# DLRM tower: top-MLP chain split into per-chunk and per-half steps, transpose groups regrouped, and the prologue and per-tile fills rescheduled across engines

A Trainium2 kernel in raw Bass, reviewed for correctness before it was run.

## The reference

~~~python
import numpy as np
import jax
import jax.numpy as jnp
def _softmax(x, axis=-1):
    return jax.nn.softmax(x, axis=axis)
def _gelu(x):
    return jax.nn.gelu(x, approximate=True)
def _silu(x):
    return jax.nn.silu(x)
def _sigmoid(x):
    return jax.nn.sigmoid(x)
def _layernorm(x, axis=-1, eps=1e-05):
    m = jnp.mean(x, axis=axis, keepdims=True)
    v = jnp.var(x, axis=axis, keepdims=True)
    return (x - m) / jnp.sqrt(v + eps)
def _scatter_add(tgt, idx, src, axis=0):
    return tgt.at[idx].add(src)
def _segment_sum(src, seg, n):
    return jax.ops.segment_sum(src, seg, n)
kernel_name = 'mk_dlrm_tower_d1_rec_r8_d8a952'
def setup_inputs(seed: int=0):
    np.random.seed(seed)
    _w = jnp.asarray
    def _rec_inputs():
        import jax
        import jax.numpy as jnp
        _tk = jax.random.key(seed)
        ids = jnp.stack([jax.random.randint(jax.random.fold_in(_tk, 200 + f), (512,), 0, v, jnp.int32) for f, v in enumerate([1250, 12500, 12500, 1000, 1250, 1250, 1250, 1250, 125000, 12500, 1250, 1250, 12500, 1250, 12500, 1000, 1000, 12500, 12500, 1000, 12500, 1250, 1000, 1250, 1250, 1250])], axis=1)
        tbl_0 = 0.05 * jax.random.normal(jax.random.fold_in(_tk, 500 + 0), (1250, 128), jnp.float32)
        tbl_1 = 0.05 * jax.random.normal(jax.random.fold_in(_tk, 500 + 1), (12500, 128), jnp.float32)
        tbl_2 = 0.05 * jax.random.normal(jax.random.fold_in(_tk, 500 + 2), (12500, 128), jnp.float32)
        tbl_3 = 0.05 * jax.random.normal(jax.random.fold_in(_tk, 500 + 3), (1000, 128), jnp.float32)
        tbl_4 = 0.05 * jax.random.normal(jax.random.fold_in(_tk, 500 + 4), (1250, 128), jnp.float32)
        tbl_5 = 0.05 * jax.random.normal(jax.random.fold_in(_tk, 500 + 5), (1250, 128), jnp.float32)
        tbl_6 = 0.05 * jax.random.normal(jax.random.fold_in(_tk, 500 + 6), (1250, 128), jnp.float32)
        tbl_7 = 0.05 * jax.random.normal(jax.random.fold_in(_tk, 500 + 7), (1250, 128), jnp.float32)
        tbl_8 = 0.05 * jax.random.normal(jax.random.fold_in(_tk, 500 + 8), (125000, 128), jnp.float32)
        tbl_9 = 0.05 * jax.random.normal(jax.random.fold_in(_tk, 500 + 9), (12500, 128), jnp.float32)
        tbl_10 = 0.05 * jax.random.normal(jax.random.fold_in(_tk, 500 + 10), (1250, 128), jnp.float32)
        tbl_11 = 0.05 * jax.random.normal(jax.random.fold_in(_tk, 500 + 11), (1250, 128), jnp.float32)
        tbl_12 = 0.05 * jax.random.normal(jax.random.fold_in(_tk, 500 + 12), (12500, 128), jnp.float32)
        tbl_13 = 0.05 * jax.random.normal(jax.random.fold_in(_tk, 500 + 13), (1250, 128), jnp.float32)
        tbl_14 = 0.05 * jax.random.normal(jax.random.fold_in(_tk, 500 + 14), (12500, 128), jnp.float32)
        tbl_15 = 0.05 * jax.random.normal(jax.random.fold_in(_tk, 500 + 15), (1000, 128), jnp.float32)
        tbl_16 = 0.05 * jax.random.normal(jax.random.fold_in(_tk, 500 + 16), (1000, 128), jnp.float32)
        tbl_17 = 0.05 * jax.random.normal(jax.random.fold_in(_tk, 500 + 17), (12500, 128), jnp.float32)
        tbl_18 = 0.05 * jax.random.normal(jax.random.fold_in(_tk, 500 + 18), (12500, 128), jnp.float32)
        tbl_19 = 0.05 * jax.random.normal(jax.random.fold_in(_tk, 500 + 19), (1000, 128), jnp.float32)
        tbl_20 = 0.05 * jax.random.normal(jax.random.fold_in(_tk, 500 + 20), (12500, 128), jnp.float32)
        tbl_21 = 0.05 * jax.random.normal(jax.random.fold_in(_tk, 500 + 21), (1250, 128), jnp.float32)
        tbl_22 = 0.05 * jax.random.normal(jax.random.fold_in(_tk, 500 + 22), (1000, 128), jnp.float32)
        tbl_23 = 0.05 * jax.random.normal(jax.random.fold_in(_tk, 500 + 23), (1250, 128), jnp.float32)
        tbl_24 = 0.05 * jax.random.normal(jax.random.fold_in(_tk, 500 + 24), (1250, 128), jnp.float32)
        tbl_25 = 0.05 * jax.random.normal(jax.random.fold_in(_tk, 500 + 25), (1250, 128), jnp.float32)
        _rk = jax.random.fold_in(_tk, 7)
        r_dense_features = -0.000520686 + 1.00062 * jax.random.normal(jax.random.fold_in(_rk, 101), (512, 128), jnp.float32)
        W_top1 = 0.0405887 * jax.random.normal(jax.random.fold_in(_tk, 801), (607, 512), jnp.float32)
        W_top2 = 0.0441942 * jax.random.normal(jax.random.fold_in(_tk, 802), (512, 256), jnp.float32)
        W_top3 = 0.0625 * jax.random.normal(jax.random.fold_in(_tk, 803), (256, 1), jnp.float32)
        b_top1 = jnp.zeros((512,), jnp.float32)
        b_top2 = jnp.zeros((256,), jnp.float32)
        return (r_dense_features, ids, tbl_0, tbl_1, tbl_2, tbl_3, tbl_4, tbl_5, tbl_6, tbl_7, tbl_8, tbl_9, tbl_10, tbl_11, tbl_12, tbl_13, tbl_14, tbl_15, tbl_16, tbl_17, tbl_18, tbl_19, tbl_20, tbl_21, tbl_22, tbl_23, tbl_24, tbl_25, W_top1, b_top1, W_top2, b_top2, W_top3)
    r_dense_features, ids, tbl_0, tbl_1, tbl_2, tbl_3, tbl_4, tbl_5, tbl_6, tbl_7, tbl_8, tbl_9, tbl_10, tbl_11, tbl_12, tbl_13, tbl_14, tbl_15, tbl_16, tbl_17, tbl_18, tbl_19, tbl_20, tbl_21, tbl_22, tbl_23, tbl_24, tbl_25, W_top1, b_top1, W_top2, b_top2, W_top3 = _rec_inputs()
    def _L0_rec_setup():
        import jax, jax.numpy as jnp
        import numpy as np
        NUM_SPARSE = 26
        EMBED_DIM = 128
        BATCH = 2048
        key = jax.random.key(seed)
        k1, k2 = jax.random.split(key)
        dense_features = jax.random.normal(k1, (BATCH, EMBED_DIM), dtype=jnp.float32)
        sparse_features = jax.random.normal(k2, (BATCH, NUM_SPARSE, EMBED_DIM), dtype=jnp.float32)
        return {'dense_features': dense_features, 'sparse_features': sparse_features}
    _L0_rec_all = _L0_rec_setup()
    _L0_rec_in = {k: v for k, v in _L0_rec_all.items() if k in ()}
    del _L0_rec_all
    return {'r_dense_features': r_dense_features, 'ids': ids, 'tbl_0': tbl_0, 'tbl_1': tbl_1, 'tbl_2': tbl_2, 'tbl_3': tbl_3, 'tbl_4': tbl_4, 'tbl_5': tbl_5, 'tbl_6': tbl_6, 'tbl_7': tbl_7, 'tbl_8': tbl_8, 'tbl_9': tbl_9, 'tbl_10': tbl_10, 'tbl_11': tbl_11, 'tbl_12': tbl_12, 'tbl_13': tbl_13, 'tbl_14': tbl_14, 'tbl_15': tbl_15, 'tbl_16': tbl_16, 'tbl_17': tbl_17, 'tbl_18': tbl_18, 'tbl_19': tbl_19, 'tbl_20': tbl_20, 'tbl_21': tbl_21, 'tbl_22': tbl_22, 'tbl_23': tbl_23, 'tbl_24': tbl_24, 'tbl_25': tbl_25, 'W_top1': W_top1, 'b_top1': b_top1, 'W_top2': W_top2, 'b_top2': b_top2, 'W_top3': W_top3}
def reference(r_dense_features, ids, tbl_0, tbl_1, tbl_2, tbl_3, tbl_4, tbl_5, tbl_6, tbl_7, tbl_8, tbl_9, tbl_10, tbl_11, tbl_12, tbl_13, tbl_14, tbl_15, tbl_16, tbl_17, tbl_18, tbl_19, tbl_20, tbl_21, tbl_22, tbl_23, tbl_24, tbl_25, W_top1, b_top1, W_top2, b_top2, W_top3):
    import jax
    import jax.numpy as jnp
    def _L0_rec_ref(dense_features, sparse_features):
        import jax, jax.numpy as jnp
        import numpy as np
        NUM_SPARSE = 26
        EMBED_DIM = 128
        BATCH = 2048
        F = NUM_SPARSE + 1
        combined = jnp.concatenate([dense_features[:, None, :], sparse_features], axis=1)
        interactions = jnp.einsum('bfd,bgd->bfg', combined, combined)
        iu, ju = jnp.triu_indices(F, k=1)
        interactions_flat = interactions[:, iu, ju]
        return jnp.concatenate([dense_features, interactions_flat], axis=1)
    e = jnp.stack([tbl_0[ids[:, 0]], tbl_1[ids[:, 1]], tbl_2[ids[:, 2]], tbl_3[ids[:, 3]], tbl_4[ids[:, 4]], tbl_5[ids[:, 5]], tbl_6[ids[:, 6]], tbl_7[ids[:, 7]], tbl_8[ids[:, 8]], tbl_9[ids[:, 9]], tbl_10[ids[:, 10]], tbl_11[ids[:, 11]], tbl_12[ids[:, 12]], tbl_13[ids[:, 13]], tbl_14[ids[:, 14]], tbl_15[ids[:, 15]], tbl_16[ids[:, 16]], tbl_17[ids[:, 17]], tbl_18[ids[:, 18]], tbl_19[ids[:, 19]], tbl_20[ids[:, 20]], tbl_21[ids[:, 21]], tbl_22[ids[:, 22]], tbl_23[ids[:, 23]], tbl_24[ids[:, 24]], tbl_25[ids[:, 25]]], axis=1)
    z = _L0_rec_ref(r_dense_features, e)
    z = z.reshape(z.shape[0], -1)
    h = jnp.concatenate([z, r_dense_features], axis=1)
    h = jnp.maximum(h @ W_top1 + b_top1, 0.0)
    h = jnp.maximum(h @ W_top2 + b_top2, 0.0)
    y = h @ W_top3
    return y
_drawn_inputs = setup_inputs
def setup_inputs(seed=0):
    import zlib
    import numpy as np
    out = dict(_drawn_inputs(seed))
    spreads = {'b_top1': (0.0, 0.1), 'b_top2': (0.0, 0.1)}
    factors = {}
    for name, (base, spread) in spreads.items():
        noise = np.random.default_rng([zlib.crc32(name.encode()), seed]).standard_normal(out[name].shape)
        drawn = base * np.exp(spread * noise) if base else spread * noise
        out[name] = jnp.asarray(drawn.astype(out[name].dtype))
    for name, factor in factors.items():
        out[name] = (out[name] * factor).astype(out[name].dtype)
    return out
~~~

## The kernel before

This version passed the check below.

~~~python
import numpy as np
import concourse.bass as bass
from concourse import mybir
from contextlib import ExitStack
TABLE_ROWS = [1250, 12500, 12500, 1000, 1250, 1250, 1250, 1250, 125000, 12500, 1250, 1250, 12500, 1250, 12500,
              1000, 1000, 12500, 12500, 1000, 12500, 1250, 1000, 1250, 1250, 1250]
TABLES = len(TABLE_ROWS)
FEATS = TABLES + 1
DIM = 128
BATCH = 512
ROWS = 128
TILES = BATCH // ROWS
H1, H2 = 512, 256
PAIRS = FEATS * (FEATS - 1) // 2
LOOKED_UP = [3, 15, 16, 19, 22, 0, 4]
GATHERED = [n for n in range(TABLES) if n not in LOOKED_UP]
NL, NGA = len(LOOKED_UP), len(GATHERED)
ORDER = [n + 1 for n in LOOKED_UP] + [0] + [n + 1 for n in GATHERED]
DENSE = NL
SHIFTS = FEATS // 2
CHUNKS = 3
CHUNK_F = FEATS // CHUNKS
CHUNK = CHUNK_F * SHIFTS
LP = 125
LP_MAIN = 120
def pair_rows():
    iu, ju = np.triu_indices(FEATS, k=1)
    row = {(int(a), int(b)): n for n, (a, b) in enumerate(zip(iu, ju))}
    rows = []
    for f in range(FEATS):
        for k in range(1, SHIFTS + 1):
            a, b = ORDER[f], ORDER[(f + k) % FEATS]
            rows.append(row[min(a, b), max(a, b)])
    return rows
def build(nc, dense, ids_gather, ids_lookup, tables, w_dense, w_pairs, b1, w2, b2, w3, out):
    fp32 = mybir.dt.float32
    fp32r = mybir.dt.float32r
    i32 = mybir.dt.int32
    ALU = mybir.AluOpType
    ACT = mybir.ActivationFunctionType
    Q = 32
    QUADS = ROWS // Q
    FIRST = DENSE
    GROUP = 4
    GROUPS = [list(range(g, min(g + GROUP, FEATS))) for g in range(FIRST, FEATS, GROUP)]
    NG = len(GROUPS)
    NG_DVE = (NG + 1) // 2
    NG_ACT = NG // 2
    K1 = H1 // 128
    WRAPPED = FEATS + SHIFTS
    COUNTS = [TABLE_ROWS[n] // LP for n in LOOKED_UP]
    CMAX = max(COUNTS)
    assert all(c * LP == TABLE_ROWS[n] for c, n in zip(COUNTS, LOOKED_UP))
    ctx = ExitStack()
    with ctx:
        def sb(name, shape, dt=fp32):
            return ctx.enter_context(nc.sbuf_tensor(name, shape, dt))
        def ps(name, shape, dt=fp32):
            return ctx.enter_context(nc.psum_tensor(name, shape, dt))
        def sem(name):
            return ctx.enter_context(nc.semaphore(name))
        identity = sb("identity", [128, 128])
        row_of = {c: sb(f"row_of{c}", [LP, c]) for c in sorted(set(COUNTS))}
        ids_all = sb("ids_all", [ROWS, TILES * NGA], i32)
        ids_now = sb("ids_now", [ROWS, 2, NGA], i32)
        w_dense_2 = sb("w_dense_2", [DIM, 2, H1])
        w_dense_sum = sb("w_dense_sum", [DIM, H1])
        w_pairs_sb = sb("w_pairs_sb", [CHUNK + 1, CHUNKS, H1])
        w2_sb = sb("w2_sb", [128, K1, H2])
        b2_sb = sb("b2_sb", [ROWS, H2])
        w3_sb = sb("w3_sb", [ROWS, H2])
        ids_wide = sb("ids_wide", [LP, NL, BATCH], i32)
        table = [sb(f"table{i}", [LP, COUNTS[i], DIM]) for i in range(NL)]
        table_high = [sb(f"table_high{i}", [LP, CMAX, DIM], fp32r) for i in range(2)]
        table_low = [sb(f"table_low{i}", [LP, CMAX, DIM], fp32r) for i in range(2)]
        one_hot = [sb(f"one_hot{i}", [LP, CMAX, BATCH], fp32r) for i in range(2)]
        looked_up = sb("looked_up", [DIM, NL, BATCH])
        rows = sb("rows", [ROWS, FEATS - FIRST, DIM])
        cols = sb("cols", [DIM, FEATS, ROWS])
        inter = sb("inter", [ROWS, WRAPPED * 32])
        packed = sb("packed", [ROWS, PAIRS])
        pairs = sb("pairs", [CHUNK + 1, CHUNKS, ROWS])
        h1 = sb("h1", [ROWS, H1])
        h1_cols = sb("h1_cols", [128, K1, ROWS])
        h2 = sb("h2", [ROWS, H2])
        h2_w3 = sb("h2_w3", [ROWS, H2])
        y = sb("y", [ROWS, 1])
        ps_cols = [ps(f"ps_cols{i}", [DIM, GROUP, ROWS]) for i in range(2)]
        ps_gram = ps("ps_gram", [128, 2, 512])
        ps_pairs = ps("ps_pairs", [128, CHUNKS, ROWS])
        ps_h1 = ps("ps_h1", [ROWS, H1])
        ps_h1_cols = ps("ps_h1_cols", [128, K1, ROWS])
        ps_h2 = ps("ps_h2", [ROWS, H2])
        ps_lookup = [ps_h1, ps_h1_cols]
        ids_loaded = sem("ids_loaded")
        ids_copied = sem("ids_copied")
        table_loaded = [sem(f"table_loaded{i}") for i in range(NL)]
        weights_loaded = sem("weights_loaded")
        dense_loaded = sem("dense_loaded")
        group_gathered = [sem(f"group_gathered{g}") for g in range(NG)]
        groups_begun = sem("groups_begun")
        identity_zeroed = sem("identity_zeroed")
        identity_ready = sem("identity_ready")
        row_of_ready = sem("row_of_ready")
        ones_ready = sem("ones_ready")
        gram_pads_ready = sem("gram_pads_ready")
        w_dense_ready = sem("w_dense_ready")
        high_ready = sem("high_ready")
        low_ready = sem("low_ready")
        one_hot_ready = sem("one_hot_ready")
        lookup_summed = sem("lookup_summed")
        lookup_copied = sem("lookup_copied")
        group_transposed = sem("group_transposed")
        cols_ready_dve = sem("cols_ready_dve")
        cols_ready_act = sem("cols_ready_act")
        looked_up_in_cols = sem("looked_up_in_cols")
        gram_ready = sem("gram_ready")
        inter_ready = sem("inter_ready")
        packed_ready = sem("packed_ready")
        pairs_transposed = sem("pairs_transposed")
        pairs_ready = sem("pairs_ready")
        h1_summed = sem("h1_summed")
        h1_ready = sem("h1_ready")
        h1_transposed = sem("h1_transposed")
        h1_cols_ready = sem("h1_cols_ready")
        h2_summed = sem("h2_summed")
        h2_biased = sem("h2_biased")
        y_ready = sem("y_ready")
        y_free = sem("y_free")
        out_stored = sem("out_stored")
        inter_at = inter[:, 0:1]
        inter_pairs = bass.AP(inter_at.tensor, inter_at.offset + 32,
                              [list(inter_at.ap[0]), [33, FEATS], [32, SHIFTS]])
        block = ctx.enter_context(nc.Block())
        @block.sync
        def _(sp):
            sp.dma_start(ids_all[:, :], ids_gather).then_inc(ids_loaded, 16)
            for i in range(NL):
                c = COUNTS[i]
                sp.dma_start(ids_wide[:, i, :], ids_lookup[i:i + 1, :].to_broadcast([LP, BATCH]))\
                  .then_inc(table_loaded[i], 16)
                sp.dma_start(table[i][0:LP_MAIN, :, :],
                             tables[LOOKED_UP[i]][0:c * LP_MAIN, :].rearrange("(p c) d -> p c d", c=c))\
                  .then_inc(table_loaded[i], 16)
                sp.dma_start(table[i][LP_MAIN:LP, :, :],
                             tables[LOOKED_UP[i]][c * LP_MAIN:, :].rearrange("(p c) d -> p c d", c=c))\
                  .then_inc(table_loaded[i], 16)
                if i == 0:
                    sp.dma_start(rows[:, 0, :], dense[0:ROWS, :]).then_inc(dense_loaded, 16)
            sp.dma_start(w_dense_2[:, :, :], w_dense.rearrange("(a p) n -> p a n", a=2)).then_inc(weights_loaded, 16)
            sp.dma_start(w_pairs_sb[0:CHUNK, :, :],
                         w_pairs.rearrange("(c p) n -> p c n", c=CHUNKS)).then_inc(weights_loaded, 16)
            sp.dma_start(w_pairs_sb[CHUNK:CHUNK + 1, CHUNKS - 1, :],
                         b1.rearrange("(a n) -> a n", a=1)).then_inc(weights_loaded, 16)
            sp.dma_start(w2_sb[:, :, :], w2.rearrange("(c p) n -> p c n", c=K1)).then_inc(weights_loaded, 16)
            sp.dma_start(b2_sb[:, :], b2.rearrange("(a n) -> a n", a=1).to_broadcast([ROWS, H2]))\
              .then_inc(weights_loaded, 16)
            sp.dma_start(w3_sb[:, :], w3.rearrange("n a -> a n").to_broadcast([ROWS, H2]))\
              .then_inc(weights_loaded, 16)
            sp.sem_inc(y_free, 1)
            with sp.Fori(0, TILES - 1) as t:
                sp.wait_ge(group_transposed, NG * (t + 1) + 1)
                sp.dma_start(rows[:, 0, :], dense[bass.ds((t + 1) * ROWS, ROWS), :]).then_inc(dense_loaded, 16)
                sp.wait_ge(y_ready, t + 1)
                sp.dma_start(out[bass.ds(t * ROWS, ROWS), :], y[:, :]).then_inc(out_stored, 16)
                sp.wait_ge(out_stored, 16 * (t + 1))
                sp.sem_inc(y_free, 1)
            sp.wait_ge(y_ready, TILES)
            sp.dma_start(out[(TILES - 1) * ROWS:, :], y[:, :]).then_inc(out_stored, 16)
            sp.wait_ge(out_stored, 16 * TILES)
        @block.gpsimd
        def _(pool):
            nc.gpsimd.memset(identity[:, :], 0.0).then_inc(identity_zeroed, 1)
            pool.wait_ge(identity_zeroed, 1)
            nc.gpsimd.affine_select(out=identity[:, :], in_=identity[:, :], compare_op=ALU.not_equal, fill=1.0,
                                    base=0, pattern=[[-1, 128]], channel_multiplier=1).then_inc(identity_ready, 1)
            for c, t in row_of.items():
                nc.gpsimd.iota(t[:, :], pattern=[[1, c]], base=0, channel_multiplier=c,
                               allow_small_or_imprecise_dtypes=True).then_inc(row_of_ready, 1)
            pool.wait_ge(ids_loaded, 16)
            with pool.Fori(0, TILES // 2) as turn:
                for half in range(2):
                    t = turn * 2 + half
                    nc.gpsimd.tensor_copy(ids_now[:, half, :], ids_all[:, bass.ds(t * NGA, NGA)])\
                      .then_inc(ids_copied, 1)
                    pool.wait_ge(ids_copied, t + 1)
                    pool.sem_inc(groups_begun, 1)
                    for g, feats in enumerate(GROUPS):
                        pool.wait_ge(group_transposed, NG * t + g + 1)
                        pool.sem_inc(groups_begun, 1)
                        for f in feats:
                            if f == DENSE:
                                continue
                            n = f - DENSE - 1
                            nc.gpsimd.indirect_dma_start(
                                out=rows[:, f - FIRST, :], out_offset=None, in_=tables[GATHERED[n]][:, :],
                                in_offset=bass.IndirectOffsetOnAxis(ap=ids_now[:, half, n:n + 1], axis=0),
                            ).then_inc(group_gathered[g], 16)
        @block.tensor
        def _(pe):
            def look_up(i):
                pe.wait_ge(high_ready, i + 1)
                pe.wait_ge(low_ready, i + 1)
                if i >= 2:
                    pe.wait_ge(lookup_copied, i - 1)
                for c in range(COUNTS[i]):
                    pe.wait_ge(one_hot_ready, sum(COUNTS[:i]) + c + 1)
                    for part in (table_high, table_low):
                        last = nc.tensor.matmul(ps_lookup[i % 2][:, :] if i % 2 == 0 else
                                                ps_h1_cols[:, :, :].rearrange("p c n -> p (c n)"),
                                                part[i % 2][:, c, :], one_hot[i % 2][:, c, :],
                                                start=c == 0 and part is table_high,
                                                stop=c == COUNTS[i] - 1 and part is table_low)
                last.then_inc(lookup_summed, 1)
            def transpose_group(g, t):
                feats = GROUPS[g]
                if g == 0:
                    pe.wait_ge(dense_loaded, 16 * (t + 1))
                    pe.wait_ge(group_gathered[g], 16 * (len(feats) - 1) * (t + 1))
                else:
                    pe.wait_ge(group_gathered[g], 16 * len(feats) * (t + 1))
                copied, to_tile = ((cols_ready_dve, NG_DVE), (cols_ready_act, NG_ACT))[g % 2]
                if g >= 2 or not isinstance(t, int):
                    pe.wait_ge(copied, to_tile * t + g // 2)
                for i, f in enumerate(feats):
                    last = nc.tensor.transpose(ps_cols[g % 2][:, i, :], rows[:, f - FIRST, :], identity[:, :])
                last.then_inc(group_transposed, 1)
            def gram(t):
                pe.wait_ge(cols_ready_dve, NG_DVE * (t + 1))
                pe.wait_ge(cols_ready_act, NG_ACT * (t + 1))
                pe.wait_ge(looked_up_in_cols, t + 1)
                for q in range(Q):
                    at = q % (Q // 2) * FEATS
                    for j in range(QUADS):
                        p = Q * j + q
                        last = nc.tensor.matmul(ps_gram[32 * j:32 * j + FEATS, q // (Q // 2), at:at + FEATS],
                                                cols[:, :, p], cols[:, :, p], start=True, stop=True,
                                                tile_position=(0, 32 * j))
                last.then_inc(gram_ready, 1)
            def layers(t, fill):
                nc.tensor.matmul(ps_h1[:, :], cols[:, DENSE, :], w_dense_sum[:, :], start=True, stop=False)
                fill(0)
                pe.wait_ge(packed_ready, t + 1)
                for c in range(CHUNKS):
                    last = nc.tensor.transpose(ps_pairs[0:CHUNK, c, :], packed[:, CHUNK * c:CHUNK * (c + 1)],
                                               identity[:, :])
                last.then_inc(pairs_transposed, 1)
                fill(1)
                pe.wait_ge(pairs_ready, t + 1)
                for c in range(CHUNKS):
                    k = CHUNK + (c == CHUNKS - 1)
                    last = nc.tensor.matmul(ps_h1[:, :], pairs[0:k, c, :], w_pairs_sb[0:k, c, :],
                                            start=False, stop=c == CHUNKS - 1)
                last.then_inc(h1_summed, 1)
                fill(2)
                pe.wait_ge(h1_ready, t + 1)
                for c in range(K1):
                    last = nc.tensor.transpose(ps_h1_cols[:, c, :], h1[:, 128 * c:128 * (c + 1)], identity[:, :])
                last.then_inc(h1_transposed, 1)
                fill(3)
                pe.wait_ge(h1_cols_ready, t + 1)
                for c in range(K1):
                    last = nc.tensor.matmul(ps_h2[:, :], h1_cols[:, c, :], w2_sb[:, c, :],
                                            start=c == 0, stop=c == K1 - 1)
                last.then_inc(h2_summed, 1)
            pe.wait_ge(identity_ready, 1)
            pe.sem_inc(group_transposed, NG)
            for n in range(max(NG, NL)):
                if n < NL:
                    look_up(n)
                if n < NG:
                    transpose_group(n, 0)
            pe.wait_ge(gram_pads_ready, 1)
            pe.wait_ge(w_dense_ready, 1)
            pe.wait_ge(lookup_copied, NL)
            with pe.Fori(0, TILES - 1) as t:
                gram(t)
                layers(t, lambda n: [transpose_group(g, t + 1) for g in range(NG) if min(g, 3) == n])
            gram(TILES - 1)
            layers(TILES - 1, lambda n: None)
        @block.scalar
        def _(act):
            def copy_group(g, t):
                act.wait_ge(group_transposed, NG * (t + 1) + g + 1)
                nc.scalar.activation(cols[:, GROUPS[g][0]:GROUPS[g][-1] + 1, :],
                                     ps_cols[1][:, 0:len(GROUPS[g]), :], ACT.Copy).then_inc(cols_ready_act, 1)
            def copy_lookup(i):
                act.wait_ge(lookup_summed, i + 1)
                src = ps_h1[:, :] if i % 2 == 0 else ps_h1_cols[:, :, :].rearrange("p c n -> p (c n)")
                nc.scalar.activation(looked_up[:, i, :], src, ACT.Copy).then_inc(lookup_copied, 1)
            def place_looked_up(t):
                at = t * ROWS
                src = looked_up[:, :, bass.ds(at, ROWS)] if not isinstance(t, int) else looked_up[:, :, at:at + ROWS]
                nc.scalar.activation(cols[:, 0:NL, :], src, ACT.Copy).then_inc(looked_up_in_cols, 1)
            def layers(t, fill):
                act.wait_ge(inter_ready, 2 * (t + 1))
                nc.scalar.activation(packed[:, :].rearrange("p (f k) -> p f k", k=SHIFTS), inter_pairs, ACT.Copy)\
                  .then_inc(packed_ready, 1)
                act.wait_ge(pairs_transposed, t + 1)
                nc.scalar.activation(pairs[0:CHUNK, :, :], ps_pairs[0:CHUNK, :, :], ACT.Copy).then_inc(pairs_ready, 1)
                fill(1)
                act.wait_ge(h1_summed, t + 1)
                nc.scalar.activation(h1[:, :], ps_h1[:, :], ACT.Relu).then_inc(h1_ready, 1)
                fill(2)
                act.wait_ge(h1_transposed, t + 1)
                nc.scalar.activation(h1_cols[:, :, :], ps_h1_cols[:, :, :], ACT.Copy).then_inc(h1_cols_ready, 1)
                fill(3)
            for n in range(max(NG, NL) + 1):
                if n < NL:
                    act.wait_ge(table_loaded[n], 48)
                    if n >= 2:
                        act.wait_ge(lookup_summed, n - 1)
                    nc.scalar.activation(table_high[n % 2][:, 0:COUNTS[n], :], table[n][:, :, :], ACT.Copy)\
                      .then_inc(high_ready, 1)
                if 1 <= n <= NL:
                    copy_lookup(n - 1)
                if n >= 1 and n - 1 < NG and (n - 1) % 2 == 1:
                    copy_group(n - 1, 0)
            act.wait_ge(lookup_copied, NL)
            place_looked_up(0)
            act.wait_ge(ones_ready, 1)
            with act.Fori(0, TILES - 1) as t:
                act.wait_ge(gram_ready, t + 1)
                place_looked_up(t + 1)
                layers(t, lambda n: [copy_group(g, t + 1) for g in range(1, NG, 2) if min(g, 3) == n])
            layers(TILES - 1, lambda n: None)
        @block.vector
        def _(dve):
            def copy_group(g, t):
                dve.wait_ge(group_transposed, NG * (t + 1) + g + 1)
                nc.vector.tensor_copy(cols[:, GROUPS[g][0]:GROUPS[g][-1] + 1, :],
                                      ps_cols[0][:, 0:len(GROUPS[g]), :]).then_inc(cols_ready_dve, 1)
            def prepare_lookup(i):
                c = COUNTS[i]
                dve.wait_ge(table_loaded[i], 48)
                if i >= 2:
                    dve.wait_ge(lookup_summed, i - 1)
                for n in range(c):
                    nc.vector.tensor_scalar(one_hot[i % 2][:, n, :], ids_wide[:, i, :], row_of[c][:, n:n + 1], None,
                                            ALU.is_equal).then_inc(one_hot_ready, 1)
                    if n == 0:
                        dve.wait_ge(high_ready, i + 1)
                        nc.vector.tensor_tensor(table_low[i % 2][:, 0:c, :], table[i][:, :, :],
                                                table_high[i % 2][:, 0:c, :].bitcast(fp32), ALU.subtract)\
                          .then_inc(low_ready, 1)
            def to_pairs(t):
                dve.wait_ge(gram_ready, t + 1)
                grams = ps_gram[:, :, 0:Q // 2 * FEATS].rearrange("p h (q m) -> p m h q", m=FEATS)
                for m, at in ((FEATS, 0), (SHIFTS, FEATS)):
                    nc.vector.transpose(inter[:, 32 * at:32 * (at + m)].rearrange("p (m h f) -> p m h f", h=2, f=Q // 2),
                                        grams[:, 0:m, :, :]).then_inc(inter_ready, 1)
            def finish(t):
                dve.wait_ge(h2_summed, t + 1)
                nc.vector.tensor_tensor(h2[:, :], ps_h2[:, :], b2_sb[:, :], ALU.add).then_inc(h2_biased, 1)
                dve.wait_ge(h2_biased, t + 1)
                dve.wait_ge(y_free, t + 1)
                nc.vector.scalar_tensor_tensor(out=h2_w3[:, :], in0=h2[:, :], scalar=0.0, in1=w3_sb[:, :],
                                               op0=ALU.max, op1=ALU.mult, accum_out=y[:, :]).then_inc(y_ready, 1)
            nc.vector.memset(ps_gram[:, :, :], 0.0).then_inc(gram_pads_ready, 1)
            nc.vector.memset(pairs[:, :, :], 1.0).then_inc(ones_ready, 1)
            dve.wait_ge(row_of_ready, len(row_of))
            for n in range(max(NG, NL)):
                if n < NL:
                    prepare_lookup(n)
                if n < NG and n % 2 == 0:
                    copy_group(n, 0)
            dve.wait_ge(weights_loaded, 6 * 16)
            nc.vector.tensor_tensor(w_dense_sum[:, :], w_dense_2[:, 0, :], w_dense_2[:, 1, :], ALU.add)\
              .then_inc(w_dense_ready, 1)
            with dve.Fori(0, TILES - 1) as t:
                to_pairs(t)
                for g in range(0, NG, 2):
                    copy_group(g, t + 1)
                finish(t)
            to_pairs(TILES - 1)
            finish(TILES - 1)
def kernel(**inputs):
    import concourse.bacc as bacc
    from concourse.bass_utils import run_bass_kernel_spmd
    nc = bacc.Bacc("TRN2", target_bir_lowering=False, num_devices=1)
    w1 = np.asarray(inputs["W_top1"])
    ids = np.asarray(inputs["ids"])
    laid_out = {
        "dense": inputs["r_dense_features"],
        "ids_gather": ids[:, GATHERED].reshape(TILES, ROWS, NGA).transpose(1, 0, 2).reshape(ROWS, TILES * NGA),
        "ids_lookup": ids[:, LOOKED_UP].T,
        **{f"tbl_{n}": inputs[f"tbl_{n}"] for n in range(TABLES)},
        "w_dense": np.concatenate([w1[:DIM], w1[DIM + PAIRS:]], axis=0),
        "w_pairs": w1[DIM:DIM + PAIRS][pair_rows()],
        "b1": inputs["b_top1"], "w2": inputs["W_top2"], "b2": inputs["b_top2"], "w3": inputs["W_top3"],
    }
    arrays, aps = {}, {}
    for name, a in laid_out.items():
        a = np.ascontiguousarray(a)
        arrays[f"in_{name}"] = a
        aps[name] = nc.dram_tensor(f"in_{name}", a.shape, mybir.dt.from_np(a.dtype), kind="ExternalInput").ap()
    out = nc.dram_tensor("out_y", (BATCH, 1), mybir.dt.float32, kind="ExternalOutput").ap()
    build(nc, aps["dense"], aps["ids_gather"], aps["ids_lookup"], [aps[f"tbl_{n}"] for n in range(TABLES)],
          aps["w_dense"], aps["w_pairs"], aps["b1"], aps["w2"], aps["b2"], aps["w3"], out)
    r = run_bass_kernel_spmd(nc, [arrays], core_ids=[0])
    return r.results[0]["out_y"]
~~~

## The change

The change shortens the latency of each tile's serial chain from the Gram matrix to the output. Packing and transposing of the pairs go chunk by chunk, and the first layer, its ReLU, its transposes and their copies go in two column halves, so that TensorE and ScalarE overlap instead of taking turns. The last gathered feature gets a transpose group of its own, so that less work waits on the last gather. The prologue lets transposes lag one lookup and copies lag two, and the second layer and `finish` move ahead of the remaining transpose groups.

~~~diff
--- before.py
+++ after.py
@@ -41,13 +41,17 @@
     Q = 32
     QUADS = ROWS // Q
     FIRST = DENSE
     GROUP = 4
-    GROUPS = [list(range(g, min(g + GROUP, FEATS))) for g in range(FIRST, FEATS, GROUP)]
+    GROUPS = [list(range(g, min(g + GROUP, FEATS - 1))) for g in range(FIRST, FEATS - 1, GROUP)] + [[FEATS - 1]]
     NG = len(GROUPS)
     NG_DVE = (NG + 1) // 2
     NG_ACT = NG // 2
+    LAG = 1
     K1 = H1 // 128
+    HALVES = 2
+    HALF = H1 // HALVES
+    KH = K1 // HALVES
     WRAPPED = FEATS + SHIFTS
     COUNTS = [TABLE_ROWS[n] // LP for n in LOOKED_UP]
     CMAX = max(COUNTS)
     assert all(c * LP == TABLE_ROWS[n] for c, n in zip(COUNTS, LOOKED_UP))
@@ -128,10 +132,11 @@
         y_ready = sem("y_ready")
         y_free = sem("y_free")
         out_stored = sem("out_stored")
         inter_at = inter[:, 0:1]
-        inter_pairs = bass.AP(inter_at.tensor, inter_at.offset + 32,
-                              [list(inter_at.ap[0]), [33, FEATS], [32, SHIFTS]])
+        def inter_pairs(c):
+            return bass.AP(inter_at.tensor, inter_at.offset + 32 + 33 * CHUNK_F * c,
+                           [list(inter_at.ap[0]), [33, CHUNK_F], [32, SHIFTS]])
         block = ctx.enter_context(nc.Block())
         @block.sync
         def _(sp):
             sp.dma_start(ids_all[:, :], ids_gather).then_inc(ids_loaded, 16)
@@ -237,46 +242,52 @@
                                                 cols[:, :, p], cols[:, :, p], start=True, stop=True,
                                                 tile_position=(0, 32 * j))
                 last.then_inc(gram_ready, 1)
             def layers(t, fill):
-                nc.tensor.matmul(ps_h1[:, :], cols[:, DENSE, :], w_dense_sum[:, :], start=True, stop=False)
+                for h in range(HALVES):
+                    nc.tensor.matmul(ps_h1[:, h * HALF:(h + 1) * HALF], cols[:, DENSE, :],
+                                     w_dense_sum[:, h * HALF:(h + 1) * HALF], start=h == 0, stop=False,
+                                     skip_group_check=True)
                 fill(0)
-                pe.wait_ge(packed_ready, t + 1)
                 for c in range(CHUNKS):
-                    last = nc.tensor.transpose(ps_pairs[0:CHUNK, c, :], packed[:, CHUNK * c:CHUNK * (c + 1)],
-                                               identity[:, :])
-                last.then_inc(pairs_transposed, 1)
+                    pe.wait_ge(packed_ready, CHUNKS * t + c + 1)
+                    nc.tensor.transpose(ps_pairs[0:CHUNK, c, :], packed[:, CHUNK * c:CHUNK * (c + 1)],
+                                        identity[:, :]).then_inc(pairs_transposed, 1)
                 fill(1)
-                pe.wait_ge(pairs_ready, t + 1)
-                for c in range(CHUNKS):
-                    k = CHUNK + (c == CHUNKS - 1)
-                    last = nc.tensor.matmul(ps_h1[:, :], pairs[0:k, c, :], w_pairs_sb[0:k, c, :],
-                                            start=False, stop=c == CHUNKS - 1)
-                last.then_inc(h1_summed, 1)
+                for h in range(HALVES):
+                    for c in range(CHUNKS):
+                        if h == 0:
+                            pe.wait_ge(pairs_ready, CHUNKS * t + c + 1)
+                        k = CHUNK + (c == CHUNKS - 1)
+                        last = nc.tensor.matmul(ps_h1[:, h * HALF:(h + 1) * HALF], pairs[0:k, c, :],
+                                                w_pairs_sb[0:k, c, h * HALF:(h + 1) * HALF],
+                                                start=False, stop=c == CHUNKS - 1, skip_group_check=True)
+                    last.then_inc(h1_summed, 1)
+                for h in range(HALVES):
+                    pe.wait_ge(h1_ready, HALVES * t + h + 1)
+                    for c in range(h * KH, (h + 1) * KH):
+                        last = nc.tensor.transpose(ps_h1_cols[:, c, :], h1[:, 128 * c:128 * (c + 1)], identity[:, :])
+                    last.then_inc(h1_transposed, 1)
+                for h in range(HALVES):
+                    pe.wait_ge(h1_cols_ready, HALVES * t + h + 1)
+                    for c in range(h * KH, (h + 1) * KH):
+                        last = nc.tensor.matmul(ps_h2[:, :], h1_cols[:, c, :], w2_sb[:, c, :],
+                                                start=c == 0, stop=c == K1 - 1)
+                last.then_inc(h2_summed, 1)
                 fill(2)
-                pe.wait_ge(h1_ready, t + 1)
-                for c in range(K1):
-                    last = nc.tensor.transpose(ps_h1_cols[:, c, :], h1[:, 128 * c:128 * (c + 1)], identity[:, :])
-                last.then_inc(h1_transposed, 1)
-                fill(3)
-                pe.wait_ge(h1_cols_ready, t + 1)
-                for c in range(K1):
-                    last = nc.tensor.matmul(ps_h2[:, :], h1_cols[:, c, :], w2_sb[:, c, :],
-                                            start=c == 0, stop=c == K1 - 1)
-                last.then_inc(h2_summed, 1)
             pe.wait_ge(identity_ready, 1)
             pe.sem_inc(group_transposed, NG)
-            for n in range(max(NG, NL)):
+            for n in range(max(NG + LAG, NL)):
                 if n < NL:
                     look_up(n)
-                if n < NG:
-                    transpose_group(n, 0)
+                if 0 <= n - LAG < NG:
+                    transpose_group(n - LAG, 0)
             pe.wait_ge(gram_pads_ready, 1)
             pe.wait_ge(w_dense_ready, 1)
             pe.wait_ge(lookup_copied, NL)
             with pe.Fori(0, TILES - 1) as t:
                 gram(t)
-                layers(t, lambda n: [transpose_group(g, t + 1) for g in range(NG) if min(g, 3) == n])
+                layers(t, lambda n: [transpose_group(g, t + 1) for g in range(NG) if min(g, 2) == n])
             gram(TILES - 1)
             layers(TILES - 1, lambda n: None)
         @block.scalar
         def _(act):
@@ -292,38 +303,45 @@
                 at = t * ROWS
                 src = looked_up[:, :, bass.ds(at, ROWS)] if not isinstance(t, int) else looked_up[:, :, at:at + ROWS]
                 nc.scalar.activation(cols[:, 0:NL, :], src, ACT.Copy).then_inc(looked_up_in_cols, 1)
             def layers(t, fill):
-                act.wait_ge(inter_ready, 2 * (t + 1))
-                nc.scalar.activation(packed[:, :].rearrange("p (f k) -> p f k", k=SHIFTS), inter_pairs, ACT.Copy)\
-                  .then_inc(packed_ready, 1)
-                act.wait_ge(pairs_transposed, t + 1)
-                nc.scalar.activation(pairs[0:CHUNK, :, :], ps_pairs[0:CHUNK, :, :], ACT.Copy).then_inc(pairs_ready, 1)
+                for c in range(CHUNKS):
+                    act.wait_ge(inter_ready, 2 * t + (1 if c == 0 else 2))
+                    nc.scalar.activation(packed[:, CHUNK * c:CHUNK * (c + 1)].rearrange("p (f k) -> p f k", k=SHIFTS),
+                                         inter_pairs(c), ACT.Copy).then_inc(packed_ready, 1)
+                for c in range(CHUNKS):
+                    act.wait_ge(pairs_transposed, CHUNKS * t + c + 1)
+                    nc.scalar.activation(pairs[0:CHUNK, c, :], ps_pairs[0:CHUNK, c, :], ACT.Copy)\
+                      .then_inc(pairs_ready, 1)
                 fill(1)
-                act.wait_ge(h1_summed, t + 1)
-                nc.scalar.activation(h1[:, :], ps_h1[:, :], ACT.Relu).then_inc(h1_ready, 1)
+                for h in range(HALVES):
+                    act.wait_ge(h1_summed, HALVES * t + h + 1)
+                    nc.scalar.activation(h1[:, h * HALF:(h + 1) * HALF], ps_h1[:, h * HALF:(h + 1) * HALF],
+                                         ACT.Relu).then_inc(h1_ready, 1)
+                for h in range(HALVES):
+                    act.wait_ge(h1_transposed, HALVES * t + h + 1)
+                    nc.scalar.activation(h1_cols[:, h * KH:(h + 1) * KH, :], ps_h1_cols[:, h * KH:(h + 1) * KH, :],
+                                         ACT.Copy).then_inc(h1_cols_ready, 1)
                 fill(2)
-                act.wait_ge(h1_transposed, t + 1)
-                nc.scalar.activation(h1_cols[:, :, :], ps_h1_cols[:, :, :], ACT.Copy).then_inc(h1_cols_ready, 1)
-                fill(3)
-            for n in range(max(NG, NL) + 1):
+            for n in range(max(NG + LAG, NL) + 2):
                 if n < NL:
                     act.wait_ge(table_loaded[n], 48)
                     if n >= 2:
                         act.wait_ge(lookup_summed, n - 1)
                     nc.scalar.activation(table_high[n % 2][:, 0:COUNTS[n], :], table[n][:, :, :], ACT.Copy)\
                       .then_inc(high_ready, 1)
-                if 1 <= n <= NL:
-                    copy_lookup(n - 1)
-                if n >= 1 and n - 1 < NG and (n - 1) % 2 == 1:
-                    copy_group(n - 1, 0)
+                if 0 <= n - 2 < NL:
+                    copy_lookup(n - 2)
+                g = n - 2 - LAG
+                if 0 <= g < NG and g % 2 == 1:
+                    copy_group(g, 0)
             act.wait_ge(lookup_copied, NL)
             place_looked_up(0)
             act.wait_ge(ones_ready, 1)
             with act.Fori(0, TILES - 1) as t:
                 act.wait_ge(gram_ready, t + 1)
                 place_looked_up(t + 1)
-                layers(t, lambda n: [copy_group(g, t + 1) for g in range(1, NG, 2) if min(g, 3) == n])
+                layers(t, lambda n: [copy_group(g, t + 1) for g in range(1, NG, 2) if min(g, 2) == n])
             layers(TILES - 1, lambda n: None)
         @block.vector
         def _(dve):
             def copy_group(g, t):
@@ -358,21 +376,23 @@
                                                op0=ALU.max, op1=ALU.mult, accum_out=y[:, :]).then_inc(y_ready, 1)
             nc.vector.memset(ps_gram[:, :, :], 0.0).then_inc(gram_pads_ready, 1)
             nc.vector.memset(pairs[:, :, :], 1.0).then_inc(ones_ready, 1)
             dve.wait_ge(row_of_ready, len(row_of))
-            for n in range(max(NG, NL)):
+            for n in range(max(NG + LAG, NL) + 2):
                 if n < NL:
                     prepare_lookup(n)
-                if n < NG and n % 2 == 0:
-                    copy_group(n, 0)
+                g = n - 2 - LAG
+                if 0 <= g < NG and g % 2 == 0:
+                    copy_group(g, 0)
             dve.wait_ge(weights_loaded, 6 * 16)
             nc.vector.tensor_tensor(w_dense_sum[:, :], w_dense_2[:, 0, :], w_dense_2[:, 1, :], ALU.add)\
               .then_inc(w_dense_ready, 1)
             with dve.Fori(0, TILES - 1) as t:
                 to_pairs(t)
-                for g in range(0, NG, 2):
+                copy_group(0, t + 1)
+                finish(t)
+                for g in range(2, NG, 2):
                     copy_group(g, t + 1)
-                finish(t)
             to_pairs(TILES - 1)
             finish(TILES - 1)
 def kernel(**inputs):
     import concourse.bacc as bacc
~~~

## The check

The check is the build for the chip, then a run in the instruction-level simulator with its race detector on. The run must end, and the outputs must be finite and agree with the reference within bounds. The ways it can end:

A. it passes
B. a data race: two accesses to the same memory (SBUF, PSUM or DRAM) that nothing orders, a PSUM bank conflict among them
C. a semaphore race: a wait that different increments can meet, or an increment or clear that is not ordered with a wait and can change what the wait sees
D. deadlock or hang: instructions wait on each other for ever, whether the build finds the cycle, the simulator stops, or the run times out
E. NaN or inf turns up in an output or on the way
F. wrong values: finite, but they differ from the reference by more than the check allows
G. a read of memory that was never written or still holds another tile's data, or an access out of bounds
H. the build refuses the kernel: no space, an operand or instruction that the hardware rules do not allow, or a check of the builder such as low-precision accumulation
I. the chip stops the program with an error

## The review, before the run

**Group arithmetic.** GROUPS is now [7–10], [11–14], [15–18], [19–22], [23–25], [26], so NG=6 and NG_DVE=NG_ACT=3. Gather increments per tile are 3, 4, 4, 4, 3 and 1 times 16, which match `16 * len(feats)` (less one for the dense row). For feature 26, `n = 18`, the last of 19 gathered tables. The copy slices `cols[:, 23:26]` and `cols[:, 26:27]` match their PSUM views. The waits `to_tile * t + g // 2` still name the copy two groups back. Safe.

**Prologue.** PE runs look_up(n), then transpose n−1. ACT runs high(n), copy_lookup(n−2), copy_group(n−3). DVE runs prepare(n), copy_group(n−3). look_up(i) needs `lookup_copied >= i-1`, which ACT supplies at its step n=i. transpose 2 needs DVE's copy of group 0, done at n=3 with no later dependency. transpose 5 needs ACT's copy of group 3 at n=6, which needs only transpose 3. No cycle.

**Main loop.** `finish(t)` now precedes DVE's copies of groups 2 and 4, and PE issues the second layer before `fill(2)`, so the wait on `h2_summed` is met. ACT's fill(1) and fill(2) copy group 1, then 3 and 5, in PE's order. `y_free` receives 1+3 increments for 4 waits. ps_h2 is reused only after the next `to_pairs`, which follows `finish` on DVE. No hang found.

**Counters.** packed_ready, pairs_transposed and pairs_ready rise by 3 per tile; h1_summed, h1_ready, h1_transposed and h1_cols_ready by 2. The waits use `CHUNKS * t + c + 1` and `HALVES * t + h + 1`. Each has a single producing engine.

**Early inter read.** Chunk 0 waits only for the first DVE transpose. Its largest index is 32+33·8+32·12=680, below 32·27=864. Chunk 2 ends at 1274, inside 1280. Safe.

**Accumulation in ps_h1.** Both halves lie in one 2 KiB bank. Only h=0 has `start=True`, which clears the whole bank's bits. The first h=1 matmul finds clear bits and overwrites, and later matmuls add. Values are right, and `cols[:, DENSE, :]` is read before group 0 is replaced.

**PSUM banks shared in flight.** The old code evacuated each of these banks only after its last PE write. The new code gives that up in three places:

- ps_pairs is 3·128 fp32, 1536 bytes, one bank. ACT finishes packing chunk 2, then needs only `act.wait_ge(pairs_transposed, CHUNKS * t + c + 1)` with c=0, which PE met earlier. The same pack releases PE's transpose of chunk 2 into that bank. ACT's read of chunk 0 and PE's write of chunk 2 start together, and nothing orders them.
- ps_h1 is exactly one bank. PE increments `h1_summed` after half 0 and goes straight into three matmuls on columns 256–511. ACT's ReLU reads columns 0–255 meanwhile.
- ps_h1_cols is one bank. After the second `h1_ready`, PE transposes blocks 2 and 3 while ACT copies blocks 0 and 1.

In all three the columns are disjoint but the bank and the 32-partition quadrants are the same. The Trainium skill's page "PSUM — Partial Sum Buffer" says a TensorE write beside a ScalarE read in one bank and quadrant is a collision even at disjoint columns, and that semaphores must guard by bank and quadrant rather than by address. No semaphore here does so. A detector that looks only at bytes would let it through; one that knows banks meets the ps_pairs pair in tile 0.

**Least trusted place.** The per-chunk `pairs_transposed` handoff, and the two half handoffs that repeat it.

**Other.** SBUF use is unchanged, PSUM still takes eight banks, and there is one more semaphore. The ones row of `pairs` is outside the copied `0:CHUNK`. fp32 numerics are as before.

Chances: A 27%, B 63%, C 2%, D 2%, E 1%, F 2%, G 1%, H 1%, I 1%.

Forecast: B

## The result

The version failed with a data race.

~~~text
PsumBankConflict: PSUM bank conflict (core 0): Activation READ(ps_pairs) and the earlier PE WRITE(ps_pairs) both use PSUM bank 4, partitions 0-31, and nothing orders them: the earlier instruction is PE instruction #277 and engine Activation is only synchronized with PE instructions through #275. Two engines may not access one 2048-byte PSUM bank within the same 32-partition quadrant at the same time, reads included and whether or not their bytes overlap (here partitions 0-116 on PE and 0-116 on Activation): the bank is one single-ported RAM per partition and the hardware does not arbitrate. On trn2 the NEFF runs to completion and NRT reports TRAINIUM_NC_ERROR_TYPE_PSUM_COLLISION (NRT_EXEC_COMPLETED_WITH_ERR, code 1004), a colliding read can return corrupted data and a colliding Activation or DVE write is mostly dropped; measured for every pairing of a PE write, an Activation read or write and a DVE read or write in one block, clean across quadrants and across banks. Order the two with a semaphore wait, or put them on different banks. (neuron-cc's scheduler fences such pairs, in a pass concourse does not run; Tile serializes the accesses to each PSUM bank.)
Prior Instruction I-728 :  PE Matmult wait:S[packed_ready]>=R[PE_tmp_725] out=[dt.float32@ps_pairs_set+256:[[384, 117], [1, 128]]] in=[dt.float32@identity_set:[[128, 128], [1, 128]], dt.float32@packed_set+234:[[351, 128], [1, 117]]] start_tensor_calc=True stop_tensor_calc=True is_transpose=True tile_size=(128, 128) tile_position=(0, 0)  update:S[pairs_transposed]++1
Current Instruction I-1026 : ACT Activation wait:S[pairs_transposed]>=R[Activation_tmp_1023] out=[dt.float32@pairs_set:[[384, 117], [1, 128]]] in=[dt.float32@ps_pairs_set:[[384, 117], [1, 128]], 0, 1, 0] func=ActivationFunctionType.Copy  update:S[pairs_ready]++1
~~~

## The repair

A later version passed the same check. Against the failing version:

~~~diff
--- before.py
+++ after.py
@@ -91,11 +91,13 @@
         y = sb("y", [ROWS, 1])
         ps_cols = [ps(f"ps_cols{i}", [DIM, GROUP, ROWS]) for i in range(2)]
         ps_gram = ps("ps_gram", [128, 2, 512])
-        ps_pairs = ps("ps_pairs", [128, CHUNKS, ROWS])
-        ps_h1 = ps("ps_h1", [ROWS, H1])
-        ps_h1_cols = ps("ps_h1_cols", [128, K1, ROWS])
-        ps_h2 = ps("ps_h2", [ROWS, H2])
-        ps_lookup = [ps_h1, ps_h1_cols]
+        bank = [ps(f"bank{i}", [128, 512]) for i in range(4)]
+        ps_lookup = bank[0:2]
+        ps_h1 = [bank[0][:, 0:HALF], bank[1][:, 0:HALF]]
+        ps_pairs = [bank[3][0:CHUNK, 0:ROWS], bank[2][0:CHUNK, 0:ROWS], ps_gram[0:CHUNK, 1, 0:ROWS]]
+        ps_h1_cols = [x.rearrange("p (c n) -> p c n", c=KH) for x in
+                      (ps_gram[:, 0, 0:KH * ROWS], bank[3][:, 0:KH * ROWS])]
+        ps_h2 = bank[2][:, 0:H2]
         ids_loaded = sem("ids_loaded")
         ids_copied = sem("ids_copied")
         table_loaded = [sem(f"table_loaded{i}") for i in range(NL)]
@@ -211,9 +213,7 @@
                 for c in range(COUNTS[i]):
                     pe.wait_ge(one_hot_ready, sum(COUNTS[:i]) + c + 1)
                     for part in (table_high, table_low):
-                        last = nc.tensor.matmul(ps_lookup[i % 2][:, :] if i % 2 == 0 else
-                                                ps_h1_cols[:, :, :].rearrange("p c n -> p (c n)"),
-                                                part[i % 2][:, c, :], one_hot[i % 2][:, c, :],
+                        last = nc.tensor.matmul(ps_lookup[i % 2][:, :], part[i % 2][:, c, :], one_hot[i % 2][:, c, :],
                                                 start=c == 0 and part is table_high,
                                                 stop=c == COUNTS[i] - 1 and part is table_low)
                 last.then_inc(lookup_summed, 1)
@@ -244,13 +244,12 @@
                 last.then_inc(gram_ready, 1)
             def layers(t, fill):
                 for h in range(HALVES):
-                    nc.tensor.matmul(ps_h1[:, h * HALF:(h + 1) * HALF], cols[:, DENSE, :],
-                                     w_dense_sum[:, h * HALF:(h + 1) * HALF], start=h == 0, stop=False,
-                                     skip_group_check=True)
+                    nc.tensor.matmul(ps_h1[h], cols[:, DENSE, :], w_dense_sum[:, h * HALF:(h + 1) * HALF],
+                                     start=True, stop=False)
                 fill(0)
                 for c in range(CHUNKS):
                     pe.wait_ge(packed_ready, CHUNKS * t + c + 1)
-                    nc.tensor.transpose(ps_pairs[0:CHUNK, c, :], packed[:, CHUNK * c:CHUNK * (c + 1)],
+                    nc.tensor.transpose(ps_pairs[c], packed[:, CHUNK * c:CHUNK * (c + 1)],
                                         identity[:, :]).then_inc(pairs_transposed, 1)
                 fill(1)
                 for h in range(HALVES):
@@ -258,19 +257,19 @@
                         if h == 0:
                             pe.wait_ge(pairs_ready, CHUNKS * t + c + 1)
                         k = CHUNK + (c == CHUNKS - 1)
-                        last = nc.tensor.matmul(ps_h1[:, h * HALF:(h + 1) * HALF], pairs[0:k, c, :],
+                        last = nc.tensor.matmul(ps_h1[h], pairs[0:k, c, :],
                                                 w_pairs_sb[0:k, c, h * HALF:(h + 1) * HALF],
-                                                start=False, stop=c == CHUNKS - 1, skip_group_check=True)
+                                                start=False, stop=c == CHUNKS - 1)
                     last.then_inc(h1_summed, 1)
                 for h in range(HALVES):
                     pe.wait_ge(h1_ready, HALVES * t + h + 1)
                     for c in range(h * KH, (h + 1) * KH):
-                        last = nc.tensor.transpose(ps_h1_cols[:, c, :], h1[:, 128 * c:128 * (c + 1)], identity[:, :])
+                        last = nc.tensor.transpose(ps_h1_cols[h][:, c - h * KH, :], h1[:, 128 * c:128 * (c + 1)], identity[:, :])
                     last.then_inc(h1_transposed, 1)
                 for h in range(HALVES):
                     pe.wait_ge(h1_cols_ready, HALVES * t + h + 1)
                     for c in range(h * KH, (h + 1) * KH):
-                        last = nc.tensor.matmul(ps_h2[:, :], h1_cols[:, c, :], w2_sb[:, c, :],
+                        last = nc.tensor.matmul(ps_h2, h1_cols[:, c, :], w2_sb[:, c, :],
                                                 start=c == 0, stop=c == K1 - 1)
                 last.then_inc(h2_summed, 1)
                 fill(2)
@@ -297,8 +296,7 @@
                                      ps_cols[1][:, 0:len(GROUPS[g]), :], ACT.Copy).then_inc(cols_ready_act, 1)
             def copy_lookup(i):
                 act.wait_ge(lookup_summed, i + 1)
-                src = ps_h1[:, :] if i % 2 == 0 else ps_h1_cols[:, :, :].rearrange("p c n -> p (c n)")
-                nc.scalar.activation(looked_up[:, i, :], src, ACT.Copy).then_inc(lookup_copied, 1)
+                nc.scalar.activation(looked_up[:, i, :], ps_lookup[i % 2][:, :], ACT.Copy).then_inc(lookup_copied, 1)
             def place_looked_up(t):
                 at = t * ROWS
                 src = looked_up[:, :, bass.ds(at, ROWS)] if not isinstance(t, int) else looked_up[:, :, at:at + ROWS]
@@ -310,17 +308,15 @@
                                          inter_pairs(c), ACT.Copy).then_inc(packed_ready, 1)
                 for c in range(CHUNKS):
                     act.wait_ge(pairs_transposed, CHUNKS * t + c + 1)
-                    nc.scalar.activation(pairs[0:CHUNK, c, :], ps_pairs[0:CHUNK, c, :], ACT.Copy)\
+                    nc.scalar.activation(pairs[0:CHUNK, c, :], ps_pairs[c], ACT.Copy)\
                       .then_inc(pairs_ready, 1)
                 fill(1)
                 for h in range(HALVES):
                     act.wait_ge(h1_summed, HALVES * t + h + 1)
-                    nc.scalar.activation(h1[:, h * HALF:(h + 1) * HALF], ps_h1[:, h * HALF:(h + 1) * HALF],
-                                         ACT.Relu).then_inc(h1_ready, 1)
+                    nc.scalar.activation(h1[:, h * HALF:(h + 1) * HALF], ps_h1[h], ACT.Relu).then_inc(h1_ready, 1)
                 for h in range(HALVES):
                     act.wait_ge(h1_transposed, HALVES * t + h + 1)
-                    nc.scalar.activation(h1_cols[:, h * KH:(h + 1) * KH, :], ps_h1_cols[:, h * KH:(h + 1) * KH, :],
-                                         ACT.Copy).then_inc(h1_cols_ready, 1)
+                    nc.scalar.activation(h1_cols[:, h * KH:(h + 1) * KH, :], ps_h1_cols[h], ACT.Copy).then_inc(h1_cols_ready, 1)
                 fill(2)
             for n in range(max(NG + LAG, NL) + 2):
                 if n < NL:
@@ -369,7 +365,7 @@
                                         grams[:, 0:m, :, :]).then_inc(inter_ready, 1)
             def finish(t):
                 dve.wait_ge(h2_summed, t + 1)
-                nc.vector.tensor_tensor(h2[:, :], ps_h2[:, :], b2_sb[:, :], ALU.add).then_inc(h2_biased, 1)
+                nc.vector.tensor_tensor(h2[:, :], ps_h2, b2_sb[:, :], ALU.add).then_inc(h2_biased, 1)
                 dve.wait_ge(h2_biased, t + 1)
                 dve.wait_ge(y_free, t + 1)
                 nc.vector.scalar_tensor_tensor(out=h2_w3[:, :], in0=h2[:, :], scalar=0.0, in1=w3_sb[:, :],
~~~

## Which parts matter

Each of these was run through the same check:

- only the part of the repair at lines 214 to 249 (from `last = nc.tensor.matmul(ps_lookup[i % 2][:, :] if i % 2 == 0 else`) of the failing version: was refused by the build ("AssertionError: matmul output partition dimension mismatch: expected 128 (lhsT free dimension), but got 512 /   line 415, in kernel: build(nc, aps["dense"], aps["ids_gather"], aps["ids_lookup"], [aps[f"tbl_{n}"] for n in range(TABLES)], /   line 204, in build: @block.tensor")
- only the part of the repair at lines 253 to 263 (from `nc.tensor.transpose(ps_pairs[0:CHUNK, c, :], packed[:, CHUNK * c:CHUNK`) of the failing version: was refused by the build ("AssertionError: matmul output partition dimension mismatch: expected 117 (lhsT free dimension), but got 3 /   line 418, in kernel: build(nc, aps["dense"], aps["ids_gather"], aps["ids_lookup"], [aps[f"tbl_{n}"] for n in range(TABLES)], /   line 204, in build: @block.tensor")
- only the part of the repair at lines 268 to 273 (from `last = nc.tensor.transpose(ps_h1_cols[:, c, :], h1[:, 128 * c:128 * (c`) of the failing version: was refused by the build ("IndexError: too many indices for AP: access pattern is 2-dimensional, but 3 were indexed /   line 418, in kernel: build(nc, aps["dense"], aps["ids_gather"], aps["ids_lookup"], [aps[f"tbl_{n}"] for n in range(TABLES)], /   line 204, in build: @block.tensor")
- only the part of the repair at lines 300 to 313 (from `src = ps_h1[:, :] if i % 2 == 0 else ps_h1_cols[:, :, :].rearrange("p `) of the failing version: was refused by the build ("AssertionError: activation partition size mismatch: AP[0] has 117 partitions, AP[1] has 3 partitions /   line 417, in kernel: build(nc, aps["dense"], aps["ids_gather"], aps["ids_lookup"], [aps[f"tbl_{n}"] for n in range(TABLES)], /   line 292, in build: @block.scalar")
- only the part of the repair at lines 318 to 372 (from `nc.scalar.activation(h1[:, h * HALF:(h + 1) * HALF], ps_h1[:, h * HALF`) of the failing version: was refused by the build ("AssertionError: activation partition size mismatch: AP[0] has 128 partitions, AP[1] has 512 partitions /   line 416, in kernel: build(nc, aps["dense"], aps["ids_gather"], aps["ids_lookup"], [aps[f"tbl_{n}"] for n in range(TABLES)], /   line 292, in build: @block.scalar")
- the repair without its part at lines 94 to 98 (from `ps_pairs = ps("ps_pairs", [128, CHUNKS, ROWS])`) of the failing version: was refused by the build ("AssertionError: matmul output partition dimension mismatch: expected 128 (lhsT free dimension), but got 512 /   line 412, in kernel: build(nc, aps["dense"], aps["ids_gather"], aps["ids_lookup"], [aps[f"tbl_{n}"] for n in range(TABLES)], /   line 204, in build: @block.tensor")

## Why

**The fault.** `ps_pairs` is `[128, CHUNKS, ROWS]` in fp32: 3·128 values, 1536 bytes per partition, all in one 2 KiB bank. The change made both sides go chunk by chunk through that bank. PE now runs `pe.wait_ge(packed_ready, CHUNKS * t + c + 1)` and one transpose per chunk. ACT runs `act.wait_ge(pairs_transposed, CHUNKS * t + c + 1)` and copies one chunk.

ACT packs all three chunks before it copies any. Finishing the pack of chunk 2 raises `packed_ready` and so releases PE's third transpose. ACT's copy of chunk 0 comes next in ACT's order, and it needs only the first transpose. Nothing orders that read with the third write.

**The message.** The PE write is at `ps_pairs_set+256` from `packed_set+234`. With CHUNK = 9·13 = 117, that is c=2. The ACT read is at `ps_pairs_set`, offset 0, which is c=0.

The numbers fit the first trip, t=0, if only matmuls and transposes are counted, from one:

- lookups: 60 table chunks × 2 parts = 120
- prologue transposes: 20
- Gram matmuls: 128
- dense matmuls in `layers`: 2
- group 0 in `fill(0)`: 4

That makes 274, so the chunk transposes are #275, #276 and #277. ACT's wait covers #275, and #277 is the reported write. The bytes are disjoint; bank and quadrant are not. The old code waited for all three transposes before one ACT copy, so it had no such pair.

**The repair.** PSUM was already full: two `ps_cols`, two banks of `ps_gram` and four others. The repair therefore re-deals banks by lifetime. The three chunks of `ps_pairs` go to `bank[3]`, `bank[2]` and the second half of `ps_gram`. ACT's read of chunk 0 and PE's write of chunk 2 now touch different banks. This removes the conflict; it does not merely silence the check.

The shared uses are ordered by waits that already existed. The third transpose into `ps_gram` follows a pack that waited for both DVE transposes out of it. The next Gram follows PE's waits on `pairs_ready` and `h1_cols_ready`. `bank[2]` serves chunk 1 and later `ps_h2`. `bank[3]` serves chunk 0 and later the second half of `ps_h1_cols`.

Splitting `ps_h1` and `ps_h1_cols` over two banks each removes the same pattern at the two half handoffs. `start=True` for both halves and the loss of `skip_group_check=True` follow from `ps_h1` having two banks. The changes to `look_up`, `copy_lookup`, `ps_lookup` and `finish` point their operands at the new banks. The new groups, `LAG`, `inter_pairs(c)`, and the new place of `finish` are untouched by the repair, and that version passed.

**What the evidence leaves open.** Every partial repair was refused by the build on a shape or index mismatch, so those runs say nothing about which separation is necessary. Only the `ps_pairs` conflict was reported; that the two half handoffs conflict as well is read from the code. A narrower change at this site would make ACT wait for `CHUNKS * (t + 1)` before its first copy (not run). It would give up the overlap of these copies with the transposes and leave the two half handoffs as they are.

## On a chip

Yes, if the two accesses overlap in time: by the skill's PSUM page, a TensorE write beside a ScalarE read in one bank and quadrant raises `PSUM_COLLISION` even at disjoint columns. The run then ends with status 1004 and the read can return wrong data, here the pairs that feed the first layer. How often the two would overlap on silicon in this kernel is not shown.

## The review in hindsight

The review was right, in the letter and in the place. The deciding step was to stop at the size of the buffer, "3·128 fp32, 1536 bytes, one bank", and then ask what orders PE's later chunk with ACT's earlier one. It saw that "The same pack releases PE's transpose of chunk 2 into that bank", and named the read of chunk 0 against the write of chunk 2 in tile 0. The tool reports that same pair.

It also kept this question apart from the counter arithmetic, which is correct: each `CHUNKS * t + c + 1` protects the bytes of its own chunk and says nothing about the bank. Its two further places, `ps_h1` and `ps_h1_cols`, are not confirmed by a message, but the repair gives both separate banks. No real flaw in the reasoning stands out.

## What to carry to other kernels

When a handoff through PSUM is split into chunks or halves so that two engines overlap, compute the byte size of the whole buffer and see which banks the pieces share. Per-piece semaphores protect the bytes; the skill's PSUM page asks for ordering by bank and quadrant, reads included. Check that pieces in flight together are on different banks, or that the reader waits for the last write to the bank and the next write to it waits for that reader. When all eight banks are taken, look for banks whose lifetimes do not overlap and name the wait that separates each pair of uses.
